# A change to a kernel

A Trainium2 kernel in raw Bass. Each change is traced through the code before it is run; then its result is given, and at the end why.

## The inputs

From the reference program:

~~~python
kernel_name = 'mk_seq_postln_d4_jaxref_r8_c8ce41'
~~~

The reference program's inputs, by name, type and shape:

~~~text
L0_attn_x: float32 [4, 512, 128]
L0_attn_QK: float32 [128, 128]
L0_attn_VO: float32 [128, 128]
L0_ffn_w1_w: float32 [512, 128]
L0_ffn_w1_s: float32 [512]
L0_ffn_w2_w: float32 [512, 128]
L0_ffn_w2_s: float32 [512]
L0_ffn_h1_w: float32 [512, 512]
L0_ffn_h1_s: float32 [512]
L0_ffn_h2_w: float32 [512, 512]
L0_ffn_h2_s: float32 [512]
L0_ffn_w3_w: float32 [128, 512]
L0_ffn_w3_s: float32 [128]
L1_attn_Wq: float32 [1024, 128]
L1_attn_Wk: float32 [256, 128]
L1_attn_Wv: float32 [256, 128]
L1_attn_Wo: float32 [128, 1024]
L1_ffn_fast_b: float32 [16, 16]
L1_ffn_w_fc: float32 [512, 128]
L1_ffn_w_proj: float32 [128, 512]
L1_ffn_u: float32 [512, 16]
L1_ffn_v: float32 [16, 128]
L1_ffn_gate: float32 []
L2_attn_W_attn: float32 [3072, 128]
L2_attn_b_attn: float32 [3072]
L2_attn_W_proj: float32 [128, 1024]
L2_attn_b_proj: float32 [128]
L2_ffn_Wg: float32 [128, 8]
L2_ffn_bg: float32 [8]
L2_ffn_W1: float32 [8, 128, 512]
L2_ffn_W2: float32 [8, 512, 128]
L2_ffn_W3: float32 [8, 128, 512]
L3_attn_Wq: float32 [128, 1024]
L3_attn_bq: float32 [1024]
L3_attn_Wk: float32 [128, 1024]
L3_attn_bk: float32 [1024]
L3_attn_Wv: float32 [128, 1024]
L3_attn_bv: float32 [1024]
L3_attn_Wo: float32 [1024, 128]
L3_attn_bo: float32 [128]
L3_ffn_router_W: float32 [128, 8]
L3_ffn_router_b: float32 [8]
L3_ffn_W1: float32 [8, 128, 512]
L3_ffn_b1: float32 [8, 512]
L3_ffn_W2: float32 [8, 512, 128]
L3_ffn_b2: float32 [8, 128]
~~~

## The kernel

This version passes the check below. Parts that the changes do not touch are left out, as marked.

~~~python
from contextlib import ExitStack
import numpy as np
import concourse.bass as bass
from concourse import mybir
FP32 = mybir.dt.float32
ALU = mybir.AluOpType
ACT = mybir.ActivationFunctionType
AX = mybir.AxisListType
P = 128
BATCH, T = 4, 512
NT = T // P
HID = 512
NM = HID // P
HD = 64
NH = 16
# ... lines 16 to 19 left out
EPS = 1e-5
# ... lines 21 to 27 left out
def score_chunks():
    def triangle(by_pe, half, k0, k1):
        hi, out = (half + 1) * HD // 2, [[]]
# ... lines 31 to 38 left out
        return [(by_pe, half, c) for c in out]
# ... lines 40 to 45 left out
def transformer(nc, inp, out, last_stage=8):
    ctx = ExitStack()
    with ctx:
        def sb(name, cols, rows=P):
            return ctx.enter_context(nc.sbuf_tensor(name, [rows, cols], FP32))
# ... lines 51 to 55 left out
        ident = sb("ident", P)
# ... lines 57 to 75 left out
        wa2 = sb("wa2", 3 * NH * HD)
        wo2 = sb("wo2", NPAIR * P)
        ba2 = sb("ba2", 3 * NPAIR)
        bp2 = sb("bp2", 1)
        bo2 = sb("bo2", 1)
        wg2 = sb("wg2", NE)
        bg2 = sb("bg2", NE)
        wq3 = sb("wq3", NH * HD)
        wk3 = sb("wk3", NH * HD)
        wv3 = sb("wv3", NH * HD)
        wo3 = sb("wo3", NPAIR * P)
        bqkv3 = sb("bqkv3", NH * HD)
        bo3 = sb("bo3", 1)
        wg3 = sb("wg3", NE)
        bg3 = sb("bg3", NE)
        b1_3 = sb("b1_3", NE * NM)
        b2_3 = sb("b2_3", P)
        x = sb("x", T)
        xT = sb("xT", T)
        rT = sb("rT", T)
        stats = sb("stats", 6 * NT)
        mv = sb("mv", 2 * NT)
# ... lines 98 to 104 stand in the diff
            a = arena[:, top[0]:top[0] + cols]
            top[0] += cols
            assert top[0] <= AR, top[0]
            return a
        mx = take(NH * NT)
        nb = take(NH * NT)
        rsum = take(NH * NT)
        rinv = take(NH * NT)
        PR = [take(T) for _ in range(6)]
        start = top[0]
        OT = take(T)
        QT = take(T)
        PT0 = take(NT * T)
        RB = take(T)
        RS = take(T)
        top[0] = start
        V = take(NT * NH * HD)
        QA = take(NPAIR * T)
        KA = take(NPAIR * T)
        PT = [take(T) for _ in range(4)]
        DG = [take(P) for _ in range(4)]
        BM = take(NT * T)
# ... lines 127 to 130 left out
        TK = take(16)
        top[0] = 0
        HA = take(NM * T)
        HB = take(NM * T)
        TMP = [take(T) for _ in range(2)]
        XS = [take(T) for _ in range(2)]
        HR = [take(T) for _ in range(3)]
        GT = take(T)
        L = take(NT * NE)
        L2 = take(NT * NE)
        F1 = take(NT * NE)
        F2 = take(NT * NE)
        EX = take(NT * NE)
        G = take(NT * NE)
        sm = take(8 * NT)
        top[0] = 0
        Q3 = [take(NH * HD) for _ in range(2)]
        K3 = [take(NH * HD) for _ in range(2)]
        PMX = take(NH * HD)
        PMN = take(NH * HD)
        RD = PMX
# ... lines 152 to 158 stand in the diff
        lat = take(HID)
        absw = take(HID)
        qw = take(HID)
        rows = take(16)
        uT = take(HID)
        vv = take(P)
        fbT = take(RANK)
        T1 = take(P)
        gate = take(1)
        psum = ctx.enter_context(nc.psum_tensor("psum", [P, 8, 512], FP32))
        psS = [psum[:, 0, :], psum[:, 1, :]]
        psT = psum[:, 2, :]
        psO = psum[:, 3, :]
        psN = psum[:, 4:6, :].rearrange("p a n -> p (a n)")
        psD = psum[:, 6:8, :].rearrange("p a n -> p (a n)")
        def tiles(a, n=P):
            return a.rearrange("p (a n) -> p a n", n=n)
        chunks = score_chunks()
        consts = sem("consts")
        small_in = sem("small_in")
        quant_in = sem("quant_in")
        weights_in = sem("weights_in")
        q_dve = sem("q_dve")
        q_ready = sem("q_ready")
        q_pe = sem("q_pe")
        q_out = sem("q_out")
        lr_pe = sem("lr_pe")
        lr_sb = sem("lr_sb")
        fold_pe = sem("fold_pe")
        n_w = [0]
        with nc.Block() as block:
            @block.sync
            def _(sp):
                sp.dma_start(uT[0:RANK, :], inp["L1_ffn_u"]).then_inc(small_in, 16)
                sp.dma_start(vv[0:RANK, :], inp["L1_ffn_v"]).then_inc(small_in, 16)
                sp.dma_start(fbT[0:RANK, 0:RANK], inp["L1_ffn_fast_b"]).then_inc(small_in, 16)
                sp.dma_start(gate, inp["L1_ffn_gate"].partition_broadcast(P)).then_inc(small_in, 16)
# ... lines 196 to 203 left out
            def _(act):
# ... lines 205 to 211 left out
                for w, name in zip(wh_0, ("h1", "h2")):
                    load(tiles(w[:], HID), inp[f"L0_ffn_{name}_w"].rearrange("(k p) n -> p k n", p=P))
                load(tiles(w3_0[:]), inp["L0_ffn_w3_w"].rearrange("(k p) n -> p k n", p=P))
# ... lines 215 to 218 left out
                for half in range(2):
                    load(tiles(wk1[:])[:, :, half * HD:(half + 1) * HD],
                         inp["L1_attn_Wk"].rearrange("d (k c) -> d k c", c=HD))
                load(wv1[:], inp["L1_attn_Wv"])
                load(tiles(wo1[:]), inp["L1_attn_Wo"].rearrange("(k p) n -> p k n", p=P))
                load(wa2[:], inp["L2_attn_W_attn"])
                load(tiles(wo2[:]), inp["L2_attn_W_proj"].rearrange("(k p) n -> p k n", p=P))
# ... lines 226 to 232 left out
                load(tiles(wo3[:]), inp["L3_attn_Wo"].rearrange("(k p) n -> p k n", p=P))
# ... lines 234 to 243 left out
            def _(pool):
                nc.gpsimd.memset(ident[:], 0.0).then_inc(consts, 1)
# ... lines 246 to 252 left out
                nc.gpsimd.affine_select(out=ident[:], in_=ident[:], compare_op=ALU.not_equal, fill=1.0,
# ... lines 254 to 259 left out
            def _(dve):
# ... lines 261 to 265 left out
                for m in range(NM + 1):
# ... lines 267 to 271 left out
                    then(nc.vector.tensor_scalar(a, w, -1.0, None, ALU.mult))
                    then(nc.vector.tensor_tensor(a, a, w, ALU.max))
                    then(nc.vector.tensor_reduce(rows[:, 0:1], a, AX.X, ALU.add))
                    then(nc.vector.tensor_scalar(rows[:, 1:2], rows[:, 0:1], 1.0 / cols, 1e-5, ALU.mult, ALU.max))
                    then(nc.vector.reciprocal(rows[:, 2:3], rows[:, 1:2]))
                    then(nc.vector.tensor_scalar(q, w, rows[:, 2:3], 2.0, ALU.mult, ALU.min))
                    then(nc.vector.tensor_scalar(q, q, -2.0, ROUND, ALU.max, ALU.add))
                    then(nc.vector.tensor_scalar(q, q, -ROUND, 1.0, ALU.add, ALU.min))
                    then(nc.vector.tensor_scalar(q, q, -1.0, None, ALU.max))
                    then(nc.vector.tensor_tensor(a, q, w, ALU.subtract))
                    then(nc.vector.tensor_tensor(a, a, w, ALU.add))
                    nc.vector.tensor_scalar(q, a, rows[:, 1:2], None, ALU.mult).then_inc(q_ready, 1)
                dve.wait_ge(small_in, 64)
                dve.wait_ge(lr_pe, 1)
                nc.vector.tensor_copy(T1[0:RANK, :], psT[0:RANK, 0:P]).then_inc(lr_sb, 1)
                dve.wait_ge(lr_pe, 2)
                then(nc.vector.tensor_scalar(absw, psS[1], gate, None, ALU.mult))
                dve.wait_ge(q_pe, NM + 1)
                nc.vector.tensor_tensor(wfc[:], absw, psS[0], ALU.add).then_inc(q_out, 1)
                nc.vector.tensor_copy(wpj[:], psO).then_inc(q_out, 1)
                dve.wait_ge(fold_pe, 1)
                nc.vector.tensor_tensor(bo2[:], bp2[:], psN[:, 0:1], ALU.add).then_inc(q_out, 1)
            @block.tensor
            def _(pe):
                pe.wait_ge(consts, 8 + NE)
                for m in range(NM + 1):
                    pe.wait_ge(q_ready, m + 1)
                    if m < NM:
                        last = nc.tensor.transpose(psS[0][:, m * P:(m + 1) * P], qw[:, 0:P], ident[:])
                    else:
                        for j in range(NM):
                            last = nc.tensor.transpose(psO[:, j * P:(j + 1) * P], qw[:, j * P:(j + 1) * P], ident[:])
                    last.then_inc(q_pe, 1)
                pe.wait_ge(small_in, 64)
                nc.tensor.matmul(psT[0:RANK, 0:P], fbT[0:RANK, 0:RANK], vv[0:RANK, :],
# ... lines 307 to 310 left out
                for p in range(NPAIR):
                    last = nc.tensor.matmul(psN[:, 0:1], wo2[:, p * P:(p + 1) * P], ba2[:, 2 * NPAIR + p:2 * NPAIR + p + 1],
# ... lines 313 to 318 left out
        def norm_sems(name):
            return {k: sem(f"{name}_{k}") for k in ("res", "resT", "stat", "aggr", "veps", "rstd", "x", "xps", "xT")}
        def attn_sems(name):
            return {k: sem(f"{name}_{k}") for k in (
                "q", "q_sb", "scores", "masked", "negmax", "probs", "xt", "pt", "pv", "rinv", "spread", "r", "r_sb", "OT",
                "proj")}
        def heads_sems(name):
            return {k: sem(f"{name}_{k}") for k in (
                "filled", "moved", "scores", "masked", "negmax", "probs", "rinv", "diag", "xt", "pt", "pv", "OT", "proj")}
        def ffn_sems(name):
            return {k: sem(f"{name}_{k}") for k in ("up", "act", "hid", "down")}
        def moe_sems(name):
            return {k: sem(f"{name}_{k}") for k in (
                "logits", "route", "exp", "gates", "gT", "gT_sb", "gb", "gb_sb", "up", "act", "hid", "downs")}
        w_in = [sem(f"w_in{j}") for j in range(NSLOT)]
        def arrived(j):
            return w_in[j % NSLOT], 16 * sum(3 if i < NE else 2 for i in range(j % NSLOT, j + 1, NSLOT))
        nrm = norm_sems("norm")
        a0, a1, a2 = attn_sems("a0"), heads_sems("a1"), heads_sems("a2")
        f0, f1 = ffn_sems("f0"), ffn_sems("f1")
        m2, m3 = moe_sems("m2"), moe_sems("m3")
        pr_ = {k: sem(f"prune_{k}") for k in ("s0", "sc", "ff", "bias", "w", "step")}
        c3 = {k: sem(f"c3_{k}") for k in ("d", "e", "w", "den", "num", "attn", "tr", "tr_sb", "proj", "qk", "qk_sb", "v", "prod", "acc", "chain", "rT")}
        def x_ready(eng, stage):
            if stage > 0:
                eng.wait_ge(nrm["xT"], stage)
        def norm_pe(pe, j):
# ... lines 346 to 355 stand in the diff
            n = nrm
            act.wait_ge(n["xps"], j + 1)
            nc.scalar.activation(xT[:], psO, ACT.Copy).then_inc(n["xT"], 1)
        def norm_dve(dve, j, f, done, value, scale=None, bias=None, twice=False):
            n = nrm
            if f is None:
                return norm_rows(dve, j)
            dve.wait_ge(done, value)
            op = ALU.mult if scale is not None else ALU.add
            by = scale if scale is not None else bias if bias is not None else 0.0
            if twice:
                nc.vector.scalar_tensor_tensor(rT[:], xT[:], 2.0, f, ALU.mult, ALU.add).then_inc(n["res"], 1)
            else:
                nc.vector.scalar_tensor_tensor(rT[:], f, by, xT[:], op, ALU.add).then_inc(n["res"], 1)
# ... lines 370 to 389 stand in the diff
            s = a0
            x_ready(pe, 0)
            nc.tensor.matmul(psN[:, 0:T], wqk0[:], xT[:], start=True, stop=True).then_inc(s["q"], 1)
            pe.wait_ge(s["q_sb"], 1)
            for u in range(NT):
                nc.tensor.matmul(psum[:, (0, 1, 6, 7)[u], :], QT[:, u * P:(u + 1) * P], xT[:], start=True, stop=True)\
                    .then_inc(s["scores"], 1)
            for u in range(NT):
                pe.wait_ge(s["probs"], u + 1)
                if u >= 2:
                    pe.wait_ge(s["pt"], u - 1)
                for kt in range(NT):
                    last = nc.tensor.transpose(psum[:, (2, 5)[u % 2], kt * P:(kt + 1) * P], PR[u][:, kt * P:(kt + 1) * P], ident[:])
                last.then_inc(s["xt"], 1)
            pe.wait_ge(s["spread"], 1)
            for i in range(NT):
                last = nc.tensor.transpose(psN[:, i * P:(i + 1) * P], RS[:, i * P:(i + 1) * P], ident[:])
            last.then_inc(s["r"], 1)
            pe.wait_ge(s["pt"], NT)
            for kt in range(NT):
                last = nc.tensor.matmul(psO, x[:, kt * P:(kt + 1) * P], PT0[:, kt * T:(kt + 1) * T],
                                        start=kt == 0, stop=kt == NT - 1)
# ... lines 412 to 414 left out
        def attn_act(act):
            s = a0
            act.wait_ge(s["q"], 1)
            nc.scalar.activation(QT, psN[:, 0:T], ACT.Copy).then_inc(s["q_sb"], 1)
            for u in range(NT):
                act.wait_ge(s["negmax"], u + 1)
                nc.scalar.activation(PR[u], psum[:, (0, 1, 6, 7)[u], :], ACT.Exp, bias=nb[:, u:u + 1],
                                     scale=float(P) ** -0.5, accum_out=rsum[:, u:u + 1]).then_inc(s["probs"], 1)
            for u in range(NT):
                act.wait_ge(s["xt"], u + 1)
                nc.scalar.activation(tiles(PT0, T)[:, :, u * P:(u + 1) * P], tiles(psum[:, (2, 5)[u % 2], :]), ACT.Copy)\
                    .then_inc(s["pt"], 1)
            act.wait_ge(s["r"], 1)
            nc.scalar.activation(RB, psN[:, 0:T], ACT.Copy).then_inc(s["r_sb"], 1)
        def attn_dve(dve):
            s = a0
            for u in range(NT):
                dve.wait_ge(s["scores"], u + 1)
                nc.vector.tensor_reduce(mx[:, u:u + 1], psum[:, (0, 1, 6, 7)[u], :], AX.X, ALU.max).then_inc(s["masked"], 1)
                dve.wait_ge(s["masked"], u + 1)
                nc.vector.tensor_scalar(nb[:, u:u + 1], mx[:, u:u + 1], -float(P) ** -0.5, None, ALU.mult)\
# ... lines 436 to 440 left out
            nc.vector.tensor_tensor(OT, psO, RB, ALU.mult).then_inc(s["OT"], 1)
        def attn_pool(pool):
            s = a0
            pool.wait_ge(s["rinv"], 1)
            nc.gpsimd.tensor_scalar(tiles(RS), rinv[:, 0:NT][:, :, None].to_broadcast([P, NT, P]), 1.0, 1.0,
                                    ALU.mult, ALU.mult).then_inc(s["spread"], 1)
        NU = NT * NH
        BS = [psum[:, j, :] for j in (0, 1, 4, 7)]
        BX = [psum[:, j, :] for j in (2, 5)]
        BO = [psum[:, j, :] for j in (3, 6)]
        BF = [BX[0], BX[1], BO[0], BO[1]]
        LX, LO = 4, 6
        class Heads:
# ... lines 454 to 457 left out
                qk = [("Q", p) for p in range(NPAIR)] + [("K", p) for p in range(NPAIR // share)]
                qk.sort(key=lambda f: (f[1], f[0] == "K"))
                self.fills = qk + [("V", j) for j in range(NT * max(1, self.vcols // 512))]
                self.n_qk = len(qk)
            def unit(self, u):
                i, p, half = u // NH, u % NH // 2, u % 2
                return i, p, slice(half * HD, (half + 1) * HD), (i + 1) * P
        A1 = Heads(2, a1, 2, wq1, wk1, wv1, wo1, None)
        A2 = Heads(4, a2, 1, wa2[:, 0:NH * HD], wa2[:, NH * HD:2 * NH * HD], wa2[:, 2 * NH * HD:3 * NH * HD], wo2, ba2)
        def heads_pe(pe, A):
            s = A.s
            x_ready(pe, A.stage)
            for j, (kind, a) in enumerate(A.fills):
                if j >= 4:
                    pe.wait_ge(s["moved"], j - 3)
                if kind == "V":
                    n = min(512, A.vcols)
                    tile, part = a // (A.vcols // n), a % (A.vcols // n)
                    last = nc.tensor.matmul(BF[j % 4][:, 0:n], xT[:, tile * P:(tile + 1) * P],
                                            A.wv[:, part * n:(part + 1) * n], start=True, stop=True)
                else:
# ... lines 479 to 487 stand in the diff
                pe.wait_ge(pr_["bias"], NT)
            for t in range(NU + LO):
                if t < NU:
                    i, p, r, n = A.unit(t)
                    if t >= 4:
                        pe.wait_ge(s["masked"], t - 3)
                    nc.tensor.matmul(BS[t % 4][:, 0:n], QA[r, p * T + i * P:p * T + (i + 1) * P],
                                     KA[r, p // A.share * T:p // A.share * T + n], start=True, stop=True)\
                        .then_inc(s["scores"], 1)
                u = t - LX
                if 0 <= u < NU:
                    n = A.unit(u)[3]
                    if u == 0:
                        pe.wait_ge(s["moved"], len(A.fills))
                    if u >= 2:
                        pe.wait_ge(s["pt"], u - 1)
                    pe.wait_ge(s["diag"], u + 1)
                    for kt in range(n // P):
                        last = nc.tensor.matmul(BX[u % 2][:, kt * P:(kt + 1) * P], PR[u % 6][:, kt * P:(kt + 1) * P],
                                                DG[u % 4], start=True, stop=True)
                    last.then_inc(s["xt"], 1)
                u = t - LO
                if 0 <= u < NU and u % 2 == 1:
                    i, p, _, n = A.unit(u)
# ... lines 512 to 515 left out
                    for kt in range(n // P):
                        for v in (u - 1, u):
                            head = v % NH if A.share == 1 else p // 2
                            c = kt * A.vcols + head * HD
                            last = nc.tensor.matmul(BO[g % 2][A.unit(v)[2], 0:P], V[:, c:c + HD],
# ... lines 521 to 523 left out
            for p in range(NPAIR):
                last = nc.tensor.matmul(psS[0], A.wo[:, p * P:(p + 1) * P], QA[:, p * T:(p + 1) * T],
                                        start=p == 0, stop=p == NPAIR - 1)
            last.then_inc(s["proj"], 1)
        def heads_act(act, A):
            s = A.s
            for j, (kind, a) in enumerate(A.fills):
                act.wait_ge(s["filled"], j + 1)
                n, bias = 512, 0.0
                if kind == "V":
                    n = min(512, A.vcols)
                    dst = V[:, a * n:(a + 1) * n]
                else:
                    dst = (QA if kind == "Q" else KA)[:, a * T:(a + 1) * T]
                    if A.bias is not None:
                        c = a + (NPAIR if kind == "K" else 0)
                        bias = A.bias[:, c:c + 1]
                nc.scalar.activation(dst, BF[j % 4][:, 0:n], ACT.Identity, bias=bias).then_inc(s["moved"], 1)
            for t in range(NU + LX):
                if t < NU:
                    n = A.unit(t)[3]
# ... lines 545 to 548 left out
                if u >= 0:
                    n = A.unit(u)[3]
# ... lines 551 to 554 left out
        def heads_dve(dve, A):
            s = A.s
            for t in range(NU + LO + 1):
                if t < NU:
                    i, _, _, n = A.unit(t)
                    mask = cmask[:, T + P - n:T + P] if A is A1 else BM[:, i * T:i * T + n]
                    if A is A2 and t % NH == 0:
# ... lines 562 to 565 left out
                    nc.vector.tensor_tensor_reduce(out=PR[t % 6][:, 0:n], in0=BS[t % 4][:, 0:n], in1=mask,
                                                   scale=1.0, scalar=-BIG, op0=ALU.add, op1=ALU.max,
                                                   accum_out=mx[:, t:t + 1]).then_inc(s["masked"], 1)
                    dve.wait_ge(s["masked"], t + 1)
                    nc.vector.tensor_scalar(nb[:, t:t + 1], mx[:, t:t + 1], -HD ** -0.5, None, ALU.mult)\
                        .then_inc(s["negmax"], 1)
                    if A is A2 and i + 1 < NT:
# ... lines 573 to 578 left out
                if 0 <= u < NU and u % 2 == 1:
                    i, p, _, _ = A.unit(u)
# ... lines 581 to 583 left out
        def heads_pool(pool, A):
            s = A.s
            for u in range(NU):
                pool.wait_ge(s["rinv"], u + 1)
                if u >= 4:
                    pool.wait_ge(s["xt"], u - 3)
                nc.gpsimd.tensor_scalar(DG[u % 4], ident[:], rinv[:, u:u + 1], 1.0, ALU.mult, ALU.mult).then_inc(s["diag"], 1)
# ... lines 591 to 603 left out
        def prune_pool(pool):
            for i in range(NT):
                pool.wait_ge(pr_["sc"], 1 + i)
                v = SC[:, i * T:(i + 1) * T]
                nc.gpsimd.affine_select(out=v, in_=v, compare_op=ALU.is_gt, fill=0.0, base=i * P,
                                        pattern=[[-1, T]], channel_multiplier=1).then_inc(pr_["step"], 1)
# ... lines 610 to 615 left out
        def prune_dve(dve):
            then(dve, nc.vector.memset(SC, 0.0))
            for i in range(NT):
                dve.wait_ge(pr_["s0"], 1 + i)
                nc.vector.tensor_scalar(SC[:, i * T + 1:i * T + (i + 1) * P], BS[i][:, 1:(i + 1) * P], HD ** -0.5, 0.0,
                                        ALU.mult, ALU.max).then_inc(pr_["sc"], 1)
            for i in range(NT):
                c = (i + 1) * P
                dve.wait_ge(pr_["ff"], i + 1)
                nc.vector.scalar_tensor_tensor(BM[:, i * T:i * T + c], BS[i][:, 0:c], -(HD ** 0.5), cmask[:, T + P - c:T + P],
                                               ALU.mult, ALU.add).then_inc(pr_["bias"], 1)
# ... lines 627 to 629 left out
        def prune_round(dve, i, r):
# ... lines 631 to 637 left out
            elif r == rounds:
                then(dve, nc.vector.max(TK[:, 0:8], src))
                t = TK[:, KEEP % 8 - 1:KEEP % 8]
                then(dve, nc.vector.tensor_scalar(E, W, t, None, ALU.is_gt, ALU.add, accum_out=TK[:, 8:9]))
                then(dve, nc.vector.tensor_scalar(TK[:, 9:10], TK[:, 8:9], -1.0, float(KEEP), ALU.mult, ALU.add))
            elif r == rounds + 1:
                t = TK[:, KEEP % 8 - 1:KEEP % 8]
                then(dve, nc.vector.tensor_scalar(E, W, t, None, ALU.is_equal))
                then(dve, nc.vector.tensor_tensor_scan(C, E, E, 0.0, ALU.add, ALU.max))
                then(dve, nc.vector.tensor_tensor(C, C, E, ALU.mult))
            elif r == rounds + 2:
                t = TK[:, KEEP % 8 - 1:KEEP % 8]
                then(dve, nc.vector.tensor_scalar(E, W, t, None, ALU.is_ge))
                then(dve, nc.vector.scalar_tensor_tensor(K, C, TK[:, 9:10], E, ALU.is_le, ALU.mult))
            elif r == rounds + 3:
                then(dve, nc.vector.tensor_tensor(K[:, i * P:c], K[:, i * P:c], ident[:], ALU.max))
                then(dve, nc.vector.tensor_scalar(K, K, -NEG, NEG, ALU.mult, ALU.add))
                nc.vector.tensor_tensor(W, W, K, ALU.add).then_inc(pr_["w"], 1)
                dve.wait_ge(pr_["w"], i + 1)
        assert KEEP % 8 > 0 and KEEP // 8 + 4 <= NH
        def ffn0_pe(pe):
# ... lines 659 to 666 left out
            for layer, (w, h) in enumerate(zip(wh_0, (HA, HB))):
                for m in range(NM):
# ... lines 669 to 674 left out
                    done = NM + layer * NM + m
                    if layer * NM + m >= 2:
                        pe.wait_ge(s["act"], done - 1)
# ... lines 678 to 701 left out
        def ffn0_dve(dve):
            s = f0
            for m in range(NM):
                dve.wait_ge(s["up"], 2 * m + 2)
                dve.wait_ge(s["act"], m + 1)
                nc.vector.scalar_tensor_tensor(HA[:, m * T:(m + 1) * T], psS[1], s_0[:, NM + m:NM + m + 1], TMP[m % 2],
                                               ALU.mult, ALU.mult).then_inc(s["hid"], 1)
# ... lines 709 to 727 left out
        def ffn1_dve(dve):
            s = f1
            for m in range(NM):
                dve.wait_ge(s["act"], m + 1)
                nc.vector.tensor_tensor(HA[:, m * T:(m + 1) * T], TMP[m % 2], psS[m % 2], ALU.mult).then_inc(s["hid"], 1)
        def moe_sp(sp, names, base):
            for e in range(NE):
# ... lines 735 to 741 left out
                sp.dma_start(tiles(slot[:, 2 * HID:3 * HID]), inp[names[1]][e].rearrange("(k p) n -> p k n", p=P))\
# ... lines 743 to 746 left out
        def moe_pe(pe, s, stage, wg, top2, base):
            x_ready(pe, stage)
            for i in range(NT):
                last = nc.tensor.matmul(psT[:, i * NE:(i + 1) * NE], xT[:, i * P:(i + 1) * P], wg[:], start=True, stop=True)
            last.then_inc(s["logits"], 1)
            pe.wait_ge(s["gates"], 1)
            if not top2:
                for i in range(NT):
                    last = nc.tensor.transpose(psO[0:NE, i * P:(i + 1) * P], G[:, i * NE:(i + 1) * NE], ident[:])
                last.then_inc(s["gT"], 1)
            def spread(e):
                if e > 0:
                    pe.wait_ge(s["gb_sb"], e)
                for i in range(NT):
                    g = G[:, i * NE + e:i * NE + e + 1]
                    last = nc.tensor.matmul(psT[:, i * P:(i + 1) * P], g.to_broadcast([P, P]), ident[:],
# ... lines 763 to 798 left out
        def moe_act(act, s, top2):
# ... lines 800 to 806 left out
            for n in range(NE * NM):
                e, m = n // NM, n % NM
                if m == 0 and not top2:
# ... lines 810 to 812 left out
                    nc.scalar.activation(XS[e % 2], psT, ACT.Copy).then_inc(s["gb_sb"], 1)
# ... lines 814 to 821 left out
        def moe_dve(dve, s, bg, top2):
# ... lines 823 to 830 left out
            l3, f13, f23, l23, ex3, g3 = (tiles(a, NE) for a in (L, F1, F2, L2, EX, G))
# ... lines 832 to 834 left out
            def first_best(dst, src):
                then(nc.vector.tensor_reduce(m1, src, AX.X, ALU.max))
                then(nc.vector.tensor_tensor(dst, src, over_tiles(m1), ALU.is_equal))
                then(nc.vector.tensor_tensor(dst, dst, pr3, ALU.mult))
# ... lines 839 to 841 left out
            then(nc.vector.tensor_tensor(l3, tiles(psT[:, 0:NT * NE], NE), bg[:, None, :].to_broadcast([P, NT, NE]), ALU.add))
            if top2:
                first_best(f13, l3)
                then(nc.vector.tensor_copy(w1, m1))
                then(nc.vector.scalar_tensor_tensor(L2, F1, NEG, L, ALU.mult, ALU.add))
# ... lines 847 to 849 left out
                then(nc.vector.tensor_scalar(w2, d, 1.0, None, ALU.add))
                then(nc.vector.reciprocal(w1, w2))
                then(nc.vector.tensor_tensor(w2, d, w1, ALU.mult))
                then(nc.vector.tensor_tensor(f13, f13, over_tiles(w1), ALU.mult))
                then(nc.vector.tensor_tensor(f23, f23, over_tiles(w2), ALU.mult))
                nc.vector.tensor_tensor(G, F1, F2, ALU.add).then_inc(s["gates"], 1)
            else:
# ... lines 857 to 859 left out
                then(nc.vector.tensor_reduce(w1, ex3, AX.X, ALU.add))
                then(nc.vector.reciprocal(w2, w1))
                then(nc.vector.tensor_tensor(ex3, ex3, over_tiles(w2), ALU.mult))
                first_best(f13, ex3)
                nc.vector.tensor_tensor(G, F1, EX, ALU.mult).then_inc(s["gates"], 1)
            for n in range(NE * NM):
                e, m = n // NM, n % NM
                if top2:
                    for ee in ([0, 1] if n == 0 else [e + 1] if m == 0 and e + 1 < NE else []):
# ... lines 869 to 871 left out
                        nc.vector.tensor_tensor(XS[ee % 2], xT[:], psT, ALU.mult).then_inc(s["gb_sb"], 1)
                    dve.wait_ge(s["up"], 2 * n + 2)
                dve.wait_ge(s["act"], n + 1)
                if n >= 3:
                    dve.wait_ge(s["downs"], n - 2)
                if top2:
                    nc.vector.tensor_tensor(HR[n % 3], TMP[n % 2], psS[1], ALU.mult).then_inc(s["hid"], 1)
                else:
                    if m == 0:
                        dve.wait_ge(s["gb_sb"], e + 1)
                    nc.vector.tensor_tensor(HR[n % 3], TMP[n % 2], XS[e % 2], ALU.mult).then_inc(s["hid"], 1)
        psV = psum[:, 0:2, :].rearrange("p a n -> p (a n)")
        psM = psum[:, 2:4, :].rearrange("p a n -> p (a n)")
        HB_ = 512
        NC = len(chunks)
        by_pe = [ch[0] for ch in chunks]
        NPE = sum(by_pe)
        NALL = NT * NC
        LOW = sum(ch[1] == 0 for ch in chunks)
        LAST_LOW = max(c for c in range(LOW) if by_pe[c])
        V0_DONE = 1 + max(c for c, ch in enumerate(chunks) if ch[2][0][0] < HD // 2)
        V1_FIRST = min(c for c, ch in enumerate(chunks) if ch[2][0][0] >= HD // 2)
        uses = [c for c in range(LOW, NC) if by_pe[c]][:7]
        LAG = 4
# ... lines 896 to 902 stand in the diff
        def pieces(n):
            return chunks[n % NC][2]
        def span(piece):
            k, nk, lo, hi, at = piece
            return slice(at, at + nk * NH * (hi - lo))
        def keys_on(a, piece):
            k, nk, lo, hi, at = piece
            v = a[:, NH * k:NH * (k + nk)].rearrange("p (k h) -> p k h", h=NH)
            return v[:, :, None, :].to_broadcast([P, nk, hi - lo, NH])
        def queries_on(a, piece):
            k, nk, lo, hi, at = piece
            return a[:, NH * lo:NH * hi][:, None, :].to_broadcast([P, nk, NH * (hi - lo)])
        def of_piece(buf, piece):
            k, nk, lo, hi, at = piece
            return buf[:, span(piece)].rearrange("p (k q h) -> p k q h", h=NH, k=nk)
        def qk_bank(tt, j):
            return psum[:, 4 + j, :] if tt == 0 else psM[:, 0:512]
        def fill_qk(pe, tt, j):
            ps = qk_bank(tt, j)
            w, row, c = (wq3, wk3)[j // 2], 32 * (j // 2), slice(j % 2 * 512, j % 2 * 512 + 512)
            if tt > 0:
                pe.wait_ge(c3["qk_sb"], 4 * tt + j)
            nc.tensor.matmul(ps, xT[:, tt * P:(tt + 1) * P], w[:, c], start=True, stop=False)
            nc.tensor.matmul(ps, ones[row:row + 1, :], bqkv3[row:row + 1, c], start=False, stop=True)\
# ... lines 927 to 931 left out
        def transpose_out(pe, tt, j):
# ... lines 933 to 936 left out
            for f in range(4):
                last = nc.tensor.transpose(psM[:, f * P:(f + 1) * P], AO[:, (4 * j + f) * P:(4 * j + f + 1) * P], ident[:])
            last.then_inc(s["tr"], 1)
        def project_out(pe, tt):
            s = c3
            pe.wait_ge(s["tr_sb"], 2 * tt + 2)
            for f in range(NPAIR):
                last = nc.tensor.matmul(psM[:, 0:P], wo3[:, f * P:(f + 1) * P], AT[:, f * P:(f + 1) * P],
                                        start=f == 0, stop=f == NPAIR - 1)
            last.then_inc(s["proj"], 1)
        def channel_pe(pe):
            s = c3
            x_ready(pe, 6)
            for j in range(4):
                fill_qk(pe, 0, j)
            fill_v(pe, 0, 0)
            for n in range(NALL):
                tt, c = n // NC, n % NC
                if by_pe[c]:
                    if tt > 0 and c == 0:
                        pe.wait_ge(s["attn"], 2 * tt - 1)
                    if tt > 0 and c == LOW:
# ... lines 959 to 965 stand in the diff
                            for kk in range(k, k + nk):
                                last = nc.tensor.matmul(ps[:, NH * lo:NH * hi], ident[:],
                                                        buf[:, at + (kk - k) * cols:at + (kk - k + 1) * cols],
                                                        start=kk == 0, stop=kk == K0[chunks[c][1]] - 1)
                        last.then_inc(s[done], 1)
                if c == 1:
                    if tt > 0:
                        pe.wait_ge(s["w"], tt * NC)
                    fill_v(pe, tt, 1)
                if c == LOW:
                    pe.wait_ge(s["d"], tt * NC + LOW)
                if c in QK_AT and tt + 1 < NT:
                    fill_qk(pe, tt + 1, QK_AT[c])
                if c in TR_AT and tt > 0:
                    if c == uses[4] and tt + 1 < NT:
                        pe.wait_ge(s["qk_sb"], 4 * tt + 8)
                    transpose_out(pe, tt - 1, TR_AT[c])
                if c == PROJ_AT and tt > 0:
                    project_out(pe, tt - 1)
                if c == V0_DONE and tt + 1 < NT:
                    pe.wait_ge(s["w"], tt * NC + V0_DONE)
# ... lines 987 to 990 left out
        def channel_act(act):
            s = c3
            def move_qk(tt, j):
                dst = (Q3, K3)[j // 2][tt % 2]
                act.wait_ge(s["qk"], 4 * tt + j + 1)
                if tt >= 2:
                    act.wait_ge(s["prod"], (tt - 1) * NC)
# ... lines 998 to 1006 left out
            for n in range(NALL):
                tt, c = n // NC, n % NC
                cols = span(pieces(n)[-1]).stop
                act.wait_ge(s["d"], n + 1)
                nc.scalar.activation(D3[n % 4][:, 0:cols], D3[n % 4][:, 0:cols], ACT.Exp).then_inc(s["e"], 1)
# ... lines 1012 to 1017 left out
        def channel_pool(pool):
            s = c3
            for n in range(NALL):
                tt, c = n // NC, n % NC
                if c == 0:
                    pool.wait_ge(s["qk_sb"], 4 * tt + 4)
                if n >= 4:
                    pool.wait_ge(s["w"], n - 3)
                    if by_pe[(n - 4) % NC]:
                        pool.wait_ge(s["den"], pe_chunks(n - 4))
                    else:
                        pool.wait_ge(s["acc"], n - 3 - pe_chunks(n - 4))
                for piece in pieces(n):
                    k, nk, lo, hi, at = piece
                    q = queries_on(Q3[tt % 2], piece).rearrange("p k (q h) -> p k q h", h=NH)
                    last = nc.gpsimd.tensor_tensor(of_piece(D3[n % 4], piece), q, keys_on(K3[tt % 2], piece), ALU.mult)
                last.then_inc(s["prod"], 1)
        def channel_dve(dve):
# ... lines 1036 to 1044 left out
                for h in range(NH):
                    kh = k.rearrange("p (c h) -> p h c", h=NH)[:, h, :]
                    for dst, op in ((PMX, ALU.max), (PMN, ALU.min)):
                        last = nc.vector.tensor_tensor_scan(dst.rearrange("p (c h) -> p h c", h=NH)[:, h, :], kh, kh,
                                                            -BIG if op == ALU.max else BIG, op, op)
                then(last)
            def maxima(tt, half):
                c = slice(half * HB_, (half + 1) * HB_)
                q = Q3[tt % 2]
                nc.vector.tensor_tensor(PMX[:, c], PMX[:, c], q[:, c], ALU.mult)
                then(nc.vector.tensor_tensor(PMN[:, c], PMN[:, c], q[:, c], ALU.mult))
                then(nc.vector.tensor_tensor(psM[:, c], PMX[:, c], PMN[:, c], ALU.max))
            def subtract(n):
                dve.wait_ge(s["prod"], n + 1)
                for piece in pieces(n):
                    d = D3[n % 4][:, span(piece)].rearrange("p (k n) -> p k n", k=piece[1])
                    last = nc.vector.tensor_tensor(d, d, queries_on(psM, piece), ALU.subtract)
                last.then_inc(s["d"], 1)
            def weigh(n):
                tt, c = n // NC, n % NC
                dve.wait_ge(s["e"], n + 1)
                if c == 0:
# ... lines 1067 to 1076 stand in the diff
                half = chunks[n % NC][1]
                dve.wait_ge(s["w"], n + 1)
# ... lines 1079 to 1085 stand in the diff
                    else:
                        nc.vector.tensor_tensor(den, den, d, ALU.add)
                        last = nc.vector.tensor_tensor(num, num, w, ALU.add)
                    if piece != pieces(n)[-1]:
                        then(last)
                    else:
                        last.then_inc(s["acc"], 1)
                        dve.wait_ge(s["acc"], n + 1 - pe_chunks(n))
            def finish(tt, half):
                lo, o, hi = half * HB_, NH * K0[half], (half + 1) * HB_
                n = tt * NC + (LAST_LOW if half == 0 else NC - 1)
                if tt > 0:
                    dve.wait_ge(s["tr"], 2 * tt - 1 + half)
                dve.wait_ge(s["den"], pe_chunks(n))
                nc.vector.reciprocal(RD[:, lo:o], psD[:, lo:o])
                then(nc.vector.tensor_tensor(DEN[half], DEN[half], psD[:, o:hi], ALU.add))
                nc.vector.reciprocal(RD[:, o:hi], DEN[half])
                dve.wait_ge(s["num"], pe_chunks(n))
                then(nc.vector.tensor_tensor(NUM[half], NUM[half], psN[:, o:hi], ALU.add))
                nc.vector.tensor_tensor(AO[:, lo:o], RD[:, lo:o], psN[:, lo:o], ALU.mult)
                nc.vector.tensor_tensor(AO[:, o:hi], RD[:, o:hi], NUM[half], ALU.mult).then_inc(s["attn"], 1)
                dve.wait_ge(s["attn"], 2 * tt + 1 + half)
            def residual(tt):
                t = slice(tt * P, (tt + 1) * P)
                dve.wait_ge(s["proj"], tt + 1)
                done = nrm["res"] if tt == NT - 1 else s["rT"]
                nc.vector.scalar_tensor_tensor(rT[:, t], psM[:, 0:P], bo3[:, 0:1], xT[:, t], ALU.add, ALU.add)\
                    .then_inc(done, 1)
# ... lines 1114 to 1118 left out
            for n in range(NALL):
                tt, c = n // NC, n % NC
                if tt > 0 and c == FINISH_TOP:
                    finish(tt - 1, 1)
                if c == FINISH_LOW:
# ... lines 1124 to 1126 left out
                if c == RESIDUAL:
# ... lines 1128 to 1131 left out
                if c == NC - 1 and tt + 1 < NT:
# ... lines 1133 to 1136 left out
                if not by_pe[c]:
# ... lines 1138 to 1141 left out
        with nc.Fori(0, BATCH) as b:
            with nc.Block() as block:
                @block.sync
                def _(sp):
                    xin = inp["L0_attn_x"][bass.ds(b, 1)].rearrange("o (i p) d -> p (o i) d", p=P)
                    sp.dma_start(tiles(x[:]), xin).then_inc(x_in, 16)
# ... lines 1148 to 1151 left out
                    sp.dma_start(y, tiles(x[:])).then_inc(y_out, 16)
                    sp.wait_ge(y_out, 16)
                @block.tensor
                def _(pe):
                    pe.wait_ge(x_in, 16)
                    for i in range(NT):
                        last = nc.tensor.transpose(psO[:, i * P:(i + 1) * P], x[:, i * P:(i + 1) * P], ident[:])
# ... lines 1159 to 1164 left out
                    heads_pe(pe, A1)
# ... lines 1166 to 1168 left out
                    heads_pe(pe, A2)
# ... lines 1170 to 1177 left out
                def _(act):
# ... lines 1179 to 1184 left out
                    heads_act(act, A1)
# ... lines 1186 to 1188 left out
                    heads_act(act, A2)
# ... lines 1190 to 1193 left out
                    norm_act(act, 6)
                    moe_act(act, m3, False)
                    norm_act(act, 7)
                @block.vector
                def _(dve):
                    attn_dve(dve)
                    norm_dve(dve, 0, psS[0], a0["proj"], 1)
                    ffn0_dve(dve)
                    norm_dve(dve, 1, psO, f0["down"], 1, scale=s_0[:, 4 * NM:4 * NM + 1])
                    heads_dve(dve, A1)
                    norm_dve(dve, 2, psS[0], a1["proj"], 1)
                    ffn1_dve(dve)
                    norm_dve(dve, 3, psO, f1["down"], 1)
                    prune_dve(dve)
                    heads_dve(dve, A2)
                    norm_dve(dve, 4, psS[0], a2["proj"], 1, bias=bo2[:, 0:1])
                    moe_dve(dve, m2, bg2, True)
                    norm_dve(dve, 5, psO, m2["downs"], NE * NM, twice=True)
                    channel_dve(dve)
                    norm_dve(dve, 6, None, None, 0)
                    moe_dve(dve, m3, bg3, False)
# ... lines 1215 to 1231 stand in the diff
_TRANSPOSED = ["L0_ffn_w1_w", "L0_ffn_w2_w", "L0_ffn_h1_w", "L0_ffn_h2_w", "L0_ffn_w3_w", "L1_attn_Wq", "L1_attn_Wk",
               "L1_attn_Wv", "L1_attn_Wo", "L1_ffn_u", "L1_ffn_fast_b", "L2_attn_W_attn", "L2_attn_W_proj"]
_BY_FEATURE_TILE = ["L0_ffn_w1_s", "L0_ffn_w2_s", "L0_ffn_h1_s", "L0_ffn_h2_s", "L0_ffn_w3_s", "L2_attn_b_attn",
                    "L2_attn_b_proj", "L3_attn_bo", "L3_ffn_b1"]
_BY_CHANNEL = ["L3_attn_Wq", "L3_attn_bq", "L3_attn_Wk", "L3_attn_bk", "L3_attn_Wv", "L3_attn_bv"]
def kernel(**inputs):
    import concourse.bacc as bacc
    from concourse.bass_utils import run_bass_kernel_spmd
    nc = bacc.Bacc("TRN2", target_bir_lowering=False, num_devices=1)
    arrays, aps = {}, {}
    for name, a in inputs.items():
        a = np.asarray(a)
        if name in _TRANSPOSED:
            a = a.T
        if name in _BY_FEATURE_TILE:
            a = a.reshape(-1, P).T
        if name in _BY_CHANNEL:
            a = a.reshape(-1, NH, HD).swapaxes(1, 2).reshape(a.shape)
        if name == "L3_attn_Wo":
            a = a.reshape(NH, HD, P).swapaxes(0, 1).reshape(a.shape)
        a = np.ascontiguousarray(a.reshape(-1) if a.ndim == 0 else a)
# ... lines 1253 to 1258 left out
~~~

## The check

Each version is built for the chip and then run in the instruction-level simulator with its race detector on. The run must end, and the outputs must be finite and agree with the reference within bounds. A version can fail by a data race, a semaphore race, a deadlock, NaN or inf, wrong values, a read of memory that it has not written, or a refusal by the build. The simulator fills memory that was never written with NaN and refuses most reads of bytes that still belong to an earlier tile.

## Change 1, to the kernel above

~~~diff
--- before.py
+++ after.py
@@ -98,7 +98,7 @@
         veps = sb("veps", NT)
         rstd = sb("rstd", NT)
         stream = [sb(f"stream{j}", SLOT) for j in range(NSLOT)]
-        AR = 22528
+        AR = 23680
         arena = sb("arena", AR)
         top = [0]
         def take(cols):
@@ -152,7 +152,7 @@
         AO = take(NH * HD)
         AT = take(NH * HD)
         D3 = [take(2048) for _ in range(4)]
-        W3 = [take(2048) for _ in range(2)]
+        W3 = [take(2048) for _ in range(3)]
         DEN = [take(NH * (HD // 2 * (f + 1) - K0[f])) for f in range(2)]
         NUM = [take(NH * (HD // 2 * (f + 1) - K0[f])) for f in range(2)]
         top[0] = 0
@@ -346,10 +346,9 @@
             n = nrm
             pe.wait_ge(n["res"], j + 1)
             for i in range(NT):
-                last = nc.tensor.transpose(psT[:, i * P:(i + 1) * P], rT[:, i * P:(i + 1) * P], ident[:])
-            last.then_inc(n["resT"], 1)
-            pe.wait_ge(n["x"], NT * (j + 1))
+                nc.tensor.transpose(psT[:, i * P:(i + 1) * P], rT[:, i * P:(i + 1) * P], ident[:]).then_inc(n["resT"], 1)
             for i in range(NT):
+                pe.wait_ge(n["x"], NT * j + i + 1)
                 last = nc.tensor.transpose(psO[:, i * P:(i + 1) * P], x[:, i * P:(i + 1) * P], ident[:])
             last.then_inc(n["xps"], 1)
         def norm_act(act, j):
@@ -370,20 +369,20 @@
             norm_rows(dve, j)
         def norm_rows(dve, j):
             n = nrm
-            dve.wait_ge(n["resT"], j + 1)
             for i in range(NT):
+                dve.wait_ge(n["resT"], NT * j + i + 1)
                 nc.vector.bn_stats(stats[:, 6 * i:6 * i + 6], psT[:, i * P:(i + 1) * P]).then_inc(n["stat"], 1)
             for i in range(NT):
                 dve.wait_ge(n["stat"], NT * j + i + 1)
                 nc.vector.bn_aggr(mv[:, 2 * i:2 * i + 2], stats[:, 6 * i:6 * i + 6]).then_inc(n["aggr"], 1)
+            dve.wait_ge(n["aggr"], NT * (j + 1))
+            nc.vector.tensor_scalar(veps[:], tiles(mv[:], 2)[:, :, 1], EPS, None, ALU.add).then_inc(n["veps"], 1)
             dve.wait_ge(n["rstd"], j + 1)
             for i in range(NT):
                 nc.vector.tensor_scalar(x[:, i * P:(i + 1) * P], psT[:, i * P:(i + 1) * P], mv[:, 2 * i:2 * i + 1],
                                         rstd[:, i:i + 1], ALU.subtract, ALU.mult).then_inc(n["x"], 1)
         def norm_pool(pool, j):
             n = nrm
-            pool.wait_ge(n["aggr"], NT * (j + 1))
-            nc.gpsimd.tensor_scalar(veps[:], tiles(mv[:], 2)[:, :, 1], EPS, 1.0, ALU.add, ALU.mult).then_inc(n["veps"], 1)
             pool.wait_ge(n["veps"], j + 1)
             nc.gpsimd.tensor_tensor(rstd[:], veps[:], mhalf[:], ALU.pow).then_inc(n["rstd"], 1)
         def attn_pe(pe):
@@ -479,9 +478,9 @@
                     w = A.wq if kind == "Q" else A.wk
                     last = nc.tensor.matmul(BF[j % 4], w[:, a * P:(a + 1) * P], xT[:], start=True, stop=True)
                 last.then_inc(s["filled"], 1)
-                if A is A2 and j == 5:
+                if A is A2 and j == 3:
                     prune_scores_pe(pe)
-                if A is A2 and j == 15:
+                if A is A2 and j == 8:
                     prune_sums_pe(pe)
             pe.wait_ge(s["moved"], A.n_qk)
             if A is A2:
@@ -896,7 +895,7 @@
         QK_AT = {c: j for j, c in enumerate(uses[0:4])}
         TR_AT = {c: j for j, c in enumerate(uses[4:6])}
         PROJ_AT = uses[6]
-        FINISH_LOW, RESIDUAL, FINISH_TOP = PROJ_AT + 1, PROJ_AT + 2, 2
+        FINISH_LOW, RESIDUAL, FINISH_TOP = PROJ_AT + 1, PROJ_AT + 2, 3
         assert uses[5] + LAG < NC and RESIDUAL + 3 <= NC and V0_DONE <= uses[6] + 2
         def pe_chunks(n):
             return n // NC * NPE + sum(by_pe[:n % NC + 1])
@@ -959,7 +958,7 @@
                         pe.wait_ge(s["attn"], 2 * tt)
                     if n == 0:
                         pe.wait_ge(s["qk_sb"], 4)
-                    for ready, ps, buf, done in (("e", psD, D3[n % 4], "den"), ("w", psN, W3[n % 2], "num")):
+                    for ready, ps, buf, done in (("e", psD, D3[n % 4], "den"), ("w", psN, W3[n % 3], "num")):
                         pe.wait_ge(s[ready], n + 1)
                         for k, nk, lo, hi, at in pieces(n):
                             cols = NH * (hi - lo)
@@ -1067,10 +1066,10 @@
                     dve.wait_ge(s["v"], 2 * tt + 1)
                 if c == V1_FIRST:
                     dve.wait_ge(s["v"], 2 * tt + 2)
-                if n >= 2 and by_pe[(n - 2) % NC]:
-                    dve.wait_ge(s["num"], pe_chunks(n - 2))
+                if n >= 3 and by_pe[(n - 3) % NC]:
+                    dve.wait_ge(s["num"], pe_chunks(n - 3))
                 for piece in pieces(n):
-                    last = nc.vector.tensor_tensor(of_piece(W3[n % 2], piece), of_piece(D3[n % 4], piece),
+                    last = nc.vector.tensor_tensor(of_piece(W3[n % 3], piece), of_piece(D3[n % 4], piece),
                                                    keys_on(psV, piece), ALU.mult)
                 last.then_inc(s["w"], 1)
             def accumulate(n):
@@ -1079,7 +1078,7 @@
                 for piece in pieces(n):
                     k, nk, lo, hi, at = piece
                     o = slice(NH * (k - K0[half]), NH * (hi - K0[half]))
-                    den, num, d, w = DEN[half][:, o], NUM[half][:, o], D3[n % 4][:, span(piece)], W3[n % 2][:, span(piece)]
+                    den, num, d, w = DEN[half][:, o], NUM[half][:, o], D3[n % 4][:, span(piece)], W3[n % 3][:, span(piece)]
                     if k == K0[half]:
                         nc.vector.tensor_copy(den, d)
                         last = nc.vector.tensor_copy(num, w)
@@ -1215,17 +1214,19 @@
                     norm_dve(dve, 7, psO, m3["downs"], NE * NM + 1)
                 @block.gpsimd
                 def _(pool):
-                    for j in range(8):
-                        if j == 0:
-                            attn_pool(pool)
-                        if j == 2:
-                            heads_pool(pool, A1)
-                        if j == 4:
-                            prune_pool(pool)
-                            heads_pool(pool, A2)
-                        if j == 6:
-                            channel_pool(pool)
-                        norm_pool(pool, j)
+                    attn_pool(pool)
+                    norm_pool(pool, 0)
+                    norm_pool(pool, 1)
+                    heads_pool(pool, A1)
+                    norm_pool(pool, 2)
+                    norm_pool(pool, 3)
+                    prune_pool(pool)
+                    heads_pool(pool, A2)
+                    norm_pool(pool, 4)
+                    norm_pool(pool, 5)
+                    channel_pool(pool)
+                    norm_pool(pool, 6)
+                    norm_pool(pool, 7)
             for s_ in loop_sems:
                 nc.sync.sem_clear(s_)
             nc.all_engine_barrier()
~~~

### Trace

1. Hunks in order.
- `AR` 22528→23680: arena column count only.
- `W3` two→three buffers of 2048 columns in the channel layout.
- `norm_pe`: each of four transposes into `psT` (bank 2) now increments `resT`; the transposes into `psO` (bank 3) wait for `x` tile by tile.
- `norm_rows`: the `resT` wait moves into the loop as `NT * j + i + 1`; the `veps` operation moves from Pool to DVE.
- `heads_pe`: `prune_scores_pe` after fill 3 instead of 5, `prune_sums_pe` after fill 8 instead of 15.
- `FINISH_TOP` 2→3.
- `channel_pe`, `weigh`, `accumulate`: `W3[n % 3]`; the reuse wait becomes `n - 3`.
- Pool body: the loop over `j` is written out.

2. Does the third `W3` fit the arena? In columns: `Q3` 2048, `K3` 2048, `PMX` and `PMN` 2048 make 6144. `AO` and `AT` bring 8192, `D3` 16384, `W3` at 3 × 2048 gives 22528. `DEN` and `NUM` add 2 × 16 × (96 − K0[0] − K0[1]). The new `AR` leaves 1152 = 32 × 36, so the sum of `K0` must be at least 60. `K0` stands in a left-out line; the constant looks cut to this layout. The growth is 1152 × 4 = 4608 bytes per partition; the total of SBUF cannot be formed from the printed lines.

3. The semaphore counts of the norm. Per norm `j`, PE adds 4 to `resT`; DVE waits for 4j+1, 4j+2, 4j+3, 4j+4. At j=0: 1 to 4. At j=3: 13 to 16. At j=7: 29 to 32, the total of eight norms. A single engine increments, with its matmuls in program order, so the value 4j+i+1 can only mean that block i of norm j is complete. The old `j + 1` wait is gone from both printed sides. The counts are consistent.

4. What does PE do while DVE runs `bn_stats`? `psT = psum[:, 2, :]`, 512 fp32 columns, is one 2 KiB bank. At j=0, PE issues transposes into columns 0:128, 128:256, 256:384 and 384:512 with no wait between them. When the first completes, `resT` is 1 and DVE passes `dve.wait_ge(n["resT"], NT * j + i + 1)` with i=0. It then issues `nc.vector.bn_stats(stats[:, 6 * i:6 * i + 6], psT[:, i * P:(i + 1) * P])`, reading columns 0:128 on all 128 partitions.

5. Is there any order between that read and PE's write of columns 128:256? PE waits on nothing after `pe.wait_ge(n["res"], j + 1)` until the `psO` loop; DVE waits for 1, not 2. So transposes 1, 2 and 3 write bank 2 while DVE reads bank 2. The columns are disjoint, but the Trainium skill, PSUM page, states that a TensorE write and a VectorE read on one bank and quadrant at once collide even at disjoint columns, raise `PSUM_COLLISION` and return mostly wrong data; semaphores must guard by bank. All four quadrants are shared here. The removed `last.then_inc(n["resT"], 1)`, met by `dve.wait_ge(n["resT"], j + 1)`, was what kept the bank with one engine. Nothing in the changed lines replaces it. The same pattern occurs at i=1 and i=2, and in every norm; at i=3 PE has finished.

6. Does the rest of the kernel share banks likewise, so that the check might accept it? In `attn_pe`, four transposes into bank 2 or 5 end in one `last.then_inc(s["xt"], 1)`. `transpose_out` ends in one `tr` increment. `finish` splits `psD` and `psN` at column 512, a bank border. In the printed lines, cross-engine hand-over goes by whole banks, so they give no sign that disjoint columns suffice.

7. The `psO` half of the norm: PE transposes `x` block 0 into bank 3 at `x` = 4j+1 while DVE still reads bank 2 for block 1. The banks differ. DVE writes `x` block 1 in SBUF while PE reads block 0, disjoint bytes with no bank rule. `psO` as `f` was read by the `res` operation, and PE waited for `res`. ACT reads `psO` only after `xps`, incremented on the last transpose. That side holds.

8. `veps` on DVE: in `mv` column 1 of each pair, out `[P, NT]`, one immediate and `None`, SBUF both ways, legal. `dve.wait_ge(n["aggr"], NT * (j + 1))` orders the reads of `mv` behind the four `bn_aggr`. Pool waits `veps` j+1; DVE's next write of `veps` comes after `rstd` j+1, which Pool raises after reading. The chain closes without a cycle.

9. Prune positions. Fills sort as Q0, K0, Q1, K1, and so on. At j=5 the loop had passed `pe.wait_ge(s["moved"], 2)`, which covers Q0 and K0; at j=3 no `moved` wait has run, because of `if j >= 4`. If `prune_scores_pe` reads `QA` and `KA` of pair 0 without its own wait, that would be a read ahead of ACT's move. Its body is in the left-out lines 591 to 603, so this stays open. `prune_sums_pe` at j=8 is likewise unseen; DVE and Pool prune work depends on the scores, not on fills 9 to 15, as far as printed.

10. `W3` rotation. `weigh(3)` writes slot 0, last used by chunk 0; the wait is `num` ≥ `pe_chunks(0)` when chunk 0 is PE's. Chunk 7 reuses slot 1 from chunk 4, and the wait names n−3 = 4. For DVE's own chunks, `accumulate` waits on `acc` before going on; its lag is in left-out lines, but it was already tight enough for two slots. PE and DVE both index `n % 3`. No missed user appears.

11. `FINISH_TOP` = 3: PE first waits `attn` ≥ 2tt at c == `LOW`. `finish` for half 1 waits `den`, `num` and `tr` from the previous row tile and earlier; PE's chunks ahead of `LOW` write half 0, banks 4 and 6. In the loop over `n`, `maxima` writes `PMX`, aliased by `RD`, at c == `RESIDUAL` and at c == NC−1. No cycle is seen. The Pool rewrite gives attn, 0, 1, A1, 2, 3, prune, A2, 4, 5, channel, 6, 7, the loop's order.

12. Weighing. The unordered bank 2 accesses of step 5 exist on every schedule, from the first norm on; the question of step 9 lies later and on unseen lines. The forecast is a data race reported as a bank conflict between the `resT` transposes and `bn_stats`. The remaining doubt is whether the detector counts by bank or by bytes.

Verdict before the run: it fails with a data race (chance of passing: 23 in 100).

### Result

The version failed with a data race.

~~~text
PsumBankConflict: PSUM bank conflict (core 0): DVE READ(psum) and the earlier PE WRITE(psum) both use PSUM bank 2, partitions 0-31, and nothing orders them: the earlier instruction is PE instruction #56 and engine DVE is only synchronized with PE instructions through #53.
Prior Instruction I-441 :  PE Matmult out=[dt.float32@psum_set+1408:[[4096, 128], [1, 128]]] in=[dt.float32@ident_set:[[128, 128], [1, 128]], dt.float32@rT_set+384:[[512, 128], [1, 128]]] start_tensor_calc=True stop_tensor_calc=True is_transpose=True tile_size=(128, 128) tile_position=(0, 0)  update:S[norm_resT]++1
Current Instruction I-4437 : DVE BNStats wait:S[norm_resT]>=1 out=[dt.float32@stats_set:[[24, 128], [1, 6]]] in=[dt.float32@psum_set+1024:[[4096, 128], [1, 128]]]  update:S[norm_stat]++1
~~~

## Trying a fix

Step 5 found it: I-441, at `psum_set+1408`, is the fourth `resT` transpose (bank 2, columns 384:512), PE #56; I-4437 is `bn_stats` of columns 0:128, which waits for `norm_resT` 1 and knows PE only through #53. The read needs all four transposes finished.

~~~diff
--- before.py
+++ after.py
@@ -370,6 +370,6 @@
         def norm_rows(dve, j):
             n = nrm
+            dve.wait_ge(n["resT"], NT * (j + 1))
             for i in range(NT):
-                dve.wait_ge(n["resT"], NT * j + i + 1)
                 nc.vector.bn_stats(stats[:, 6 * i:6 * i + 6], psT[:, i * P:(i + 1) * P]).then_inc(n["stat"], 1)
             for i in range(NT):
~~~

Four increments per norm make `NT * (j + 1)` reachable, 4 at j=0 and 32 at j=7, and every write of bank 2 then precedes the first `bn_stats`. PE raises `resT` without needing DVE in between, so no deadlock arises. The main risk is hidden behind this fault: `prune_scores_pe` after fill 3 has no printed `moved` wait ahead of it, and the prune bodies are unseen. They likely carry their own waits. Chance of passing: 77 in 100.

The patched version passed the check.

The run confirms that waiting for all four transposes removes the conflict (the patched version was not run on a chip). The patch cures the fault but gives up the overlap of transposes with `bn_stats`; the four `resT` increments now serve as one signal. The remark that the prune bodies "likely carry their own waits" guessed at left-out lines; the passing run shows only that the check found no fault there.

## Why change 1 failed

The deciding rule is on the Trainium skill's PSUM page and in the message: two engines on one bank and quadrant must be ordered, even at disjoint columns. Before the change, one `last.then_inc(n["resT"], 1)`, met by `dve.wait_ge(n["resT"], j + 1)`, kept DVE off the bank until all four transposes had finished. By that page a chip would be harmed when the accesses overlap, with `PSUM_COLLISION` and wrong read data (not run).

The trace in hindsight. The forecast was right, and step 5 decided it. The doubt in step 12, bank or bytes, is settled: bank. Steps 2 and 9 rested on left-out lines (`K0`, the prune bodies), as did the lag in step 10 and part of step 11. The patched version keeps `AR`, the three `W3` slots, `j == 3`, `j == 8` and `FINISH_TOP` 3, so the simulator accepts those together; the chip stays open.

To carry over. When one completion increment after several matmuls is split into one per matmul, check that the blocks lie in different PSUM banks or different quadrants, or that a reader on another engine still waits for the last matmul into its bank and quadrant, or that the later matmuls there wait for that reader: an early reader conflicts with later writes there that are not ordered behind it, even at other columns.
